# Moving the index-shift step of the summed weight chunks (half_idx) from GPSIMD to the scalar engine

A Trainium2 kernel in raw Bass, reviewed for correctness before it was run.

## The reference

~~~python
import numpy as np
import jax
import jax.numpy as jnp
def _softmax(x, axis=-1):
    return jax.nn.softmax(x, axis=axis)
def _gelu(x):
    return jax.nn.gelu(x, approximate=True)
def _silu(x):
    return jax.nn.silu(x)
def _sigmoid(x):
    return jax.nn.sigmoid(x)
def _layernorm(x, axis=-1, eps=1e-05):
    m = jnp.mean(x, axis=axis, keepdims=True)
    v = jnp.var(x, axis=axis, keepdims=True)
    return (x - m) / jnp.sqrt(v + eps)
def _scatter_add(tgt, idx, src, axis=0):
    return tgt.at[idx].add(src)
def _segment_sum(src, seg, n):
    return jax.ops.segment_sum(src, seg, n)
kernel_name = 'mk_adaln_d1_jaxref_r4_08cac4'
def setup_inputs(seed: int=0):
    np.random.seed(seed)
    _w = jnp.asarray
    def _L0_attn_setup():
        import jax, jax.numpy as jnp
        import numpy as np
        ROPE_DIM = 64
        GN_GROUPS = 32
        GN_CHANNELS = 512
        GN_EPS = 1e-05
        def rope_rotate(x):
            T = x.shape[-2]
            inv_freq = 1.0 / 10000.0 ** (jnp.arange(0, ROPE_DIM, 2, dtype=jnp.float32) / ROPE_DIM)
            freqs = jnp.arange(T, dtype=jnp.float32)[:, None] * inv_freq[None, :]
            freqs = jnp.repeat(freqs, 2, axis=-1)
            cos, sin = (jnp.cos(freqs), jnp.sin(freqs))
            xr = x[..., :ROPE_DIM]
            x1, x2 = (xr[..., 0::2], xr[..., 1::2])
            rot = jnp.stack((-x2, x1), axis=-1).reshape(xr.shape)
            xr = xr * cos + rot * sin
            return jnp.concatenate([xr, x[..., ROPE_DIM:]], axis=-1)
        def group_norm_rows(x2d, weight, bias):
            N, Cc = x2d.shape
            xg = x2d.reshape(N, GN_GROUPS, Cc // GN_GROUPS)
            mu = xg.mean(-1, keepdims=True)
            var = xg.var(-1, keepdims=True)
            xn = ((xg - mu) * jax.lax.rsqrt(var + GN_EPS)).reshape(N, Cc)
            return xn * weight + bias
        def _reference_tuple_inner(X, S_n, W_Q, hh_b, gn_weight, gn_bias):
            B, T, _ = X.shape
            Q = jax.nn.relu(rope_rotate(X @ W_Q))
            H = jnp.tanh(Q + hh_b)
            C = H.shape[-1]
            out = group_norm_rows(H.reshape(-1, C), gn_weight, gn_bias).reshape(B, T, C)
            out = jnp.swapaxes(out, -2, -1).reshape(B, T, C)
            return (out, S_n)
        key = jax.random.key(seed)
        ks = jax.random.split(key, 4)
        B, T, I, C = (2, 1024, 512, 512)
        X = jax.random.normal(ks[0], (B, T, I), dtype=jnp.float32)
        S_n = jnp.zeros((B, C), dtype=jnp.float32)
        W_Q = jax.random.normal(ks[1], (I, C), dtype=jnp.float32) / I
        hh_b = jax.random.normal(ks[2], (C,), dtype=jnp.float32) * 0.02
        gn_weight = jnp.ones((C,), dtype=jnp.float32)
        gn_bias = jnp.zeros((C,), dtype=jnp.float32)
        return {'X': X, 'S_n': S_n, 'W_Q': W_Q, 'hh_b': hh_b, 'gn_weight': gn_weight, 'gn_bias': gn_bias}
    _L0_attn_in = _L0_attn_setup()
    def _L0_ffn_setup():
        import jax, jax.numpy as jnp
        import numpy as np
        HIDDEN = 512
        INTER = 1376
        LUT_SIZE = 16
        def _ghost_linear(x, idx, lut):
            w = lut[idx]
            return jnp.einsum('bsh,oh->bso', x, w)
        key = jax.random.key(seed)
        k_x, k_lut, k_g, k_u, k_d = jax.random.split(key, 5)
        x = jax.random.normal(k_x, (2, 1024, HIDDEN), dtype=jnp.float32)
        lut = jax.random.normal(k_lut, (LUT_SIZE,), dtype=jnp.float32) * 0.02
        gate_idx = jax.random.randint(k_g, (INTER, HIDDEN), 0, LUT_SIZE, dtype=jnp.int32)
        up_idx = jax.random.randint(k_u, (INTER, HIDDEN), 0, LUT_SIZE, dtype=jnp.int32)
        down_idx = jax.random.randint(k_d, (HIDDEN, INTER), 0, LUT_SIZE, dtype=jnp.int32)
        return {'x': x, 'lut': lut, 'gate_idx': gate_idx, 'up_idx': up_idx, 'down_idx': down_idx}
    _L0_ffn_in = _L0_ffn_setup()
    _L0_c = _w((lambda *s: np.random.randn(*s).astype(np.float32) * 0.05)(2, 512))
    _L0_wmod = _w((lambda *s: np.random.randn(*s).astype(np.float32) * 0.05)(512, 6 * 512) * 512 ** (-0.5))
    _d = {'L0_attn_X': _L0_attn_in['X'], 'L0_attn_S_n': _L0_attn_in['S_n'], 'L0_attn_W_Q': _L0_attn_in['W_Q'], 'L0_attn_hh_b': _L0_attn_in['hh_b'], 'L0_attn_gn_weight': _L0_attn_in['gn_weight'], 'L0_attn_gn_bias': _L0_attn_in['gn_bias'], 'L0_ffn_lut': _L0_ffn_in['lut'], 'L0_ffn_gate_idx': _L0_ffn_in['gate_idx'], 'L0_ffn_up_idx': _L0_ffn_in['up_idx'], 'L0_ffn_down_idx': _L0_ffn_in['down_idx'], 'L0_c': _L0_c, 'L0_wmod': _L0_wmod}
    _x0 = _d['L0_attn_X']
    _d['L0_attn_X'] = jax.random.normal(jax.random.fold_in(jax.random.key(seed), 1), (2, 2048, 512), dtype=_x0.dtype)
    del _x0
    return _d
def reference(L0_attn_X, L0_attn_S_n, L0_attn_W_Q, L0_attn_hh_b, L0_attn_gn_weight, L0_attn_gn_bias, L0_ffn_lut, L0_ffn_gate_idx, L0_ffn_up_idx, L0_ffn_down_idx, L0_c, L0_wmod):
    def _L0_attn_ref(X, S_n, W_Q, hh_b, gn_weight, gn_bias):
        import jax, jax.numpy as jnp
        import numpy as np
        ROPE_DIM = 64
        GN_GROUPS = 32
        GN_CHANNELS = 512
        GN_EPS = 1e-05
        def rope_rotate(x):
            T = x.shape[-2]
            inv_freq = 1.0 / 10000.0 ** (jnp.arange(0, ROPE_DIM, 2, dtype=jnp.float32) / ROPE_DIM)
            freqs = jnp.arange(T, dtype=jnp.float32)[:, None] * inv_freq[None, :]
            freqs = jnp.repeat(freqs, 2, axis=-1)
            cos, sin = (jnp.cos(freqs), jnp.sin(freqs))
            xr = x[..., :ROPE_DIM]
            x1, x2 = (xr[..., 0::2], xr[..., 1::2])
            rot = jnp.stack((-x2, x1), axis=-1).reshape(xr.shape)
            xr = xr * cos + rot * sin
            return jnp.concatenate([xr, x[..., ROPE_DIM:]], axis=-1)
        def group_norm_rows(x2d, weight, bias):
            N, Cc = x2d.shape
            xg = x2d.reshape(N, GN_GROUPS, Cc // GN_GROUPS)
            mu = xg.mean(-1, keepdims=True)
            var = xg.var(-1, keepdims=True)
            xn = ((xg - mu) * jax.lax.rsqrt(var + GN_EPS)).reshape(N, Cc)
            return xn * weight + bias
        def _reference_tuple_inner(X, S_n, W_Q, hh_b, gn_weight, gn_bias):
            B, T, _ = X.shape
            Q = jax.nn.relu(rope_rotate(X @ W_Q))
            H = jnp.tanh(Q + hh_b)
            C = H.shape[-1]
            out = group_norm_rows(H.reshape(-1, C), gn_weight, gn_bias).reshape(B, T, C)
            out = jnp.swapaxes(out, -2, -1).reshape(B, T, C)
            return (out, S_n)
        return _reference_tuple_inner(X, S_n, W_Q, hh_b, gn_weight, gn_bias)[0]
    def _L0_ffn_ref(x, lut, gate_idx, up_idx, down_idx):
        import jax, jax.numpy as jnp
        import numpy as np
        HIDDEN = 512
        INTER = 1376
        LUT_SIZE = 16
        def _ghost_linear(x, idx, lut):
            w = lut[idx]
            return jnp.einsum('bsh,oh->bso', x, w)
        gate = _ghost_linear(x, gate_idx, lut)
        up = _ghost_linear(x, up_idx, lut)
        h = jax.nn.silu(gate) * up
        return _ghost_linear(h, down_idx, lut)
    x = L0_attn_X
    mod = (_silu(L0_c) @ L0_wmod).reshape(L0_c.shape[0], 6, 1, -1)
    sa, ca, ga, sb, cb, gb = (mod[:, 0], mod[:, 1], mod[:, 2], mod[:, 3], mod[:, 4], mod[:, 5])
    ga = (2 * (ga >= 0) - 1) * jnp.maximum(jnp.abs(ga), 0.25)
    gb = (2 * (gb >= 0) - 1) * jnp.maximum(jnp.abs(gb), 0.25)
    h = _layernorm(x, axis=-1) * (1 + ca) + sa
    x = x + ga * _L0_attn_ref(h, L0_attn_S_n, L0_attn_W_Q, L0_attn_hh_b, L0_attn_gn_weight, L0_attn_gn_bias)
    h = _layernorm(x, axis=-1) * (1 + cb) + sb
    x = x + gb * _L0_ffn_ref(h, L0_ffn_lut, L0_ffn_gate_idx, L0_ffn_up_idx, L0_ffn_down_idx)
    return x
_drawn_inputs = setup_inputs
def setup_inputs(seed=0):
    import zlib
    import numpy as np
    out = dict(_drawn_inputs(seed))
    spreads = {'L0_attn_S_n': (0.0, 0.1),
     'L0_attn_gn_weight': (1.0, 0.2),
     'L0_attn_gn_bias': (0.0, 0.341)}
    factors = {}
    for name, (base, spread) in spreads.items():
        noise = np.random.default_rng([zlib.crc32(name.encode()), seed]).standard_normal(out[name].shape)
        drawn = base * np.exp(spread * noise) if base else spread * noise
        out[name] = jnp.asarray(drawn.astype(out[name].dtype))
    for name, factor in factors.items():
        out[name] = (out[name] * factor).astype(out[name].dtype)
    return out
~~~

## The kernel before

This version passed the check below.

Parts that the change does not touch are left out, as marked.

~~~python
from contextlib import ExitStack, contextmanager
import numpy as np
import concourse.bass as bass
from concourse import mybir
F32 = mybir.dt.float32
F16 = mybir.dt.float16
I32 = mybir.dt.int32
ALU = mybir.AluOpType
ACT = mybir.ActivationFunctionType
AX = mybir.AxisListType.X
RMAX = bass.bass_isa.ReduceOp.max
P = 128
BATCH, T, C = 2, 2048, 512
BLK = 512
A = BLK // P
K = C // P
NB = T // BLK
F = 1376
J = -(-F // P)
F_LAST = F - (J - 1) * P
GRP, GSZ = 32, 16
ROPE = 64
S = 2
G = BATCH * NB // S
LUT = 16
EPS = 1e-5
RSQRT_SEED = float(0x5F3759DF)
EXP1 = float(1 << 23)
SA, CA, GA, SB, CB, GB = range(6)
NCH = 3 * J
AHEAD = 4
SUMMED = AHEAD * NB + 6
POOL_PAIRS = 2
V, HALF = LUT // 2, P // 2
SPLIT = ((0, 0), (0, 1), (1, 0))
class Steps:
# ... lines 37 to 47 left out
    def loop(self, first, end, per):
# ... lines 49 to 53 left out
        self.base, self.n = start + (end - first) * per, 0
def reach(eng, sem, value):
    if not isinstance(value, int) or value > 0:
        eng.wait_ge(sem, value)
def build(nc, x, wq, hh_b, gn_w, gn_b, lut, idx, c_t, wmod, cos, sin, out):
    x2_dram = nc.dram_tensor("x2_dram", (BATCH, NB, P, A * C), F32, kind="Internal").ap()
    bias_dram = nc.dram_tensor("bias_dram", (BATCH, P, K * C), F32, kind="Internal").ap()
# ... lines 61 to 63 left out
    with ExitStack() as ctx:
        def sb(name, shape, dt):
            return ctx.enter_context(nc.sbuf_tensor(name, shape, dt))
        def sem(name):
            return ctx.enter_context(nc.semaphore(name))
        w_all = sb("w_all", [P, 2 * NCH * BLK], F16)
        W = [w_all[:, h * NCH * BLK:(h + 1) * NCH * BLK] for h in range(2)]
        MOD_AT = (0, 8, NCH, 16, NCH + 16, NCH + 24)
        DIAG_AT = 24
# ... lines 73 to 78 left out
        H = work[:, 0:A * C].rearrange("p (a n) -> p a n", a=A)
        hq_all = work[:, A * C:2 * A * C].bitcast(F16)
        hq = [hq_all[:, h * K * BLK:(h + 1) * K * BLK].rearrange("p (k n) -> p k n", k=K) for h in range(2)]
        R = [sb(f"R{i}", [P, A * C], F32) for i in range(2)]
# ... lines 83 to 85 left out
        WQ = [sb(f"WQ{h}", [P, K, C], F16) for h in range(2)]
# ... lines 87 to 101 left out
        esel = sb("esel", [P, P // 2], F32)
        shift = sb("shift", [P, 1], F32)
        lutD = sb("lutD", [P, LUT // 2], F32)
        st = sb("st", [P, A, 6], F32)
# ... lines 106 to 110 left out
        ps = ctx.enter_context(nc.psum_tensor("ps", [P, 8 * BLK], F32))
        def bank(i):
            return ps[:, i * BLK:(i + 1) * BLK]
        GU, TB, QY = (0, 1, 2, 3), (4, 5), (6, 7)
        def part(t, i):
            return t[:, i * BLK:(i + 1) * BLK]
        onehot = [hid[i][:, 0:LUT * BLK].rearrange("p (v h n) -> p v h n", v=V, h=2) for i in range(2)]
        idx_sum = [hid[i][:, LUT * BLK:(LUT + 4) * BLK].bitcast(I32).rearrange("p (h n) -> p h n", h=2)
                   for i in range(2)]
        idx16 = [hid[i][:, (LUT + 4) * BLK:(LUT + 6) * BLK].rearrange("p (h n) -> p h n", h=2) for i in range(2)]
        bias_rows = [h2[b].rearrange("p s k n -> p (s k n)").bitcast(F32) for b in range(BATCH)]
        idx_sel = [h32[:, i].bitcast(I32) for i in range(2)]
# ... lines 123 to 125 left out
        (c_wqmax, c_wqall, c_sq, c_isq, c_s, c_is, c_sh, c_kappa, c_kappa2, c_e, c_tmp) = \
            (col[:, i:i + 1] for i in range(11))
        def idx_loaded(w, par):
            if isinstance(w, int) and w < SUMMED:
                return 16 * (w - par) + 32
            return 8 * (w - par) + 16 + 8 * SUMMED
        x_in = sem("x_in"); x_in_h = sem("x_in_h"); rows_in = [sem("rows_in0"), sem("rows_in1")]
        wq_in = sem("wq_in"); const_in = sem("const_in"); rope_in = sem("rope_in")
        mod_in = [sem(f"mod_in{s}") for s in range(6)]
        idx_in = [sem("idx_in0"), sem("idx_in1")]
        x2_out = sem("x2_out"); x2_rest = sem("x2_rest"); y_out = [sem("y_out0"), sem("y_out1")]
        id_zero = sem("id_zero"); id_ready = sem("id_ready"); wq_all = sem("wq_all")
# ... lines 138 to 145 left out
        g_ready = sem("g_ready"); gt_ready = sem("gt_ready"); x2_ready = sem("x2_ready")
        lut_split = sem("lut_split"); esel_ready = sem("esel_ready"); diag_ready = sem("diag_ready")
        idx_used = sem("idx_used"); idx16_ready = sem("idx16_ready")
        onehot_ready = sem("onehot_ready"); w_sum = sem("w_sum")
        bias_rows_ready = sem("bias_rows_ready"); bias_out = sem("bias_out"); rows_added = [sem("rows_added0"), sem("rows_added1")]
        bit_ready = sem("bit_ready"); w_hi = sem("w_hi"); pool_pairs = sem("pool_pairs")
# ... lines 152 to 156 left out
        SELECT_AFTER = [u * 7 // 4 for u in range(NCH - SUMMED)]
        LN_A = [0, 1, 2, 3, 8, 9, 10, 11]
        LN_B = [4, 5, 6, 7, 12, 13, 14, 15]
        R_A = [0, 1, 2, 3, 6, 7, 8, 9]
        R_D = [4, 5, 10, 11, 12, 13, 14, 15]
        @block.sync
        def _(sp):
            def load_x(src, m, tile=xa):
                reach(sp, xt_ready, K * m if tile is xa else 0)
                sp.dma_start(tile[:], src).then_inc(x_in if tile is xa else x_in_h, 16)
            def load_idx(w, par):
                if isinstance(w, int) and w < SUMMED:
                    reach(sp, idx16_ready, w - 1)
                    for d in range(2):
                        sp.dma_start(idx_sum[par][d * HALF:(d + 1) * HALF],
                                     idx[w].rearrange("(h p) n -> p h n", h=2)).then_inc(idx_in[par], 16)
                else:
                    reach(sp, idx_used, w - 1 - SUMMED)
                    sp.dma_start(idx_sel[par], idx[w] if isinstance(w, int) else
                                 idx[bass.ds(w, 1)].squeeze(0)).then_inc(idx_in[par], 16)
            def load_rows(r, src):
                sp.dma_start(R[r].rearrange("p (q n) -> p q n", q=A), src).then_inc(rows_in[r], 16)
# ... lines 179 to 201 left out
            for s in (SB, CB, GB):
                load_mod(s)
            for w in range(2, AHEAD):
                load_idx(w, w % 2)
            def store_bias(b):
                sp.wait_ge(bias_rows_ready, b + 1)
                sp.dma_start(bias_dram[b], bias_rows[b]).then_inc(bias_out, 16)
            for q in range(NB):
                if q == 0:
                    store_bias(0)
                if q + 1 < NB:
                    load_x(x_toks[0, q + 1], q + 1)
                    reach(sp, x2_out, 16 * q)
                    load_rows((q + 1) % 2, rows_of_block(0, q + 1))
                last = q == NB - 1
                for w in range(AHEAD * (q + 1), AHEAD * (q + 2) - last):
                    load_idx(w, w % 2)
                if last:
                    store_bias(1)
                if not last:
                    sp.wait_ge(x2_ready, K * (q + 1))
                    sp.dma_start(x2_of_block(0, q), R[q % 2].rearrange("p (q n) -> p q n", q=A)).then_inc(x2_out, 16)
                else:
                    for k in range(K):
                        sp.wait_ge(x2_ready, K * q + k + 1)
                        sp.dma_start(x2_rows[0, k][:, q], R[q % 2][:, k * C:(k + 1) * C]) \
                          .then_inc(x2_rest if k else x2_out, 16)
            sp.wait_ge(x2_out, 16 * NB)
            load_x(x2_rows[0, 0], LN_B[0])
            load_idx(AHEAD * (NB + 1) - 1, 1)
            sp.wait_ge(x2_rest, 16 * (K - 1))
            load_x(x2_rows[0, 1], LN_B[1], H)
            for w in range(AHEAD * (NB + 1), SUMMED):
                load_idx(w, w % 2)
            sp.wait_ge(lo_ready, K * (LN_B[1] + 1))
            for w in (SUMMED, SUMMED + 1):
                load_idx(w, w % 2)
            with sp.Fori(SUMMED // 2 + 1, NCH // 2) as i:
                for par in range(2):
                    load_idx(2 * i + par, par)
# ... lines 242 to 265 left out
            for g in range(G):
                if g == 0:
                    sp.wait_ge(w_built, NCH)
                    load_ffn_block(S)
                if g == 1:
                    for q in range(NB):
                        n = NB + q
                        if q == 0:
                            sp.wait_ge(y_out[R_A[n] % 2], 16 * A)
                            load_rows(R_A[n] % 2, rows_of_block(1, 0))
                        if q + 1 < NB:
                            load_x(x_toks[1, q + 1], LN_A[n] + 1)
                            if q == 0:
                                sp.wait_ge(y_out[R_A[n + 1] % 2], 16 * A)
                            reach(sp, x2_out, 16 * n)
                            load_rows(R_A[n + 1] % 2, rows_of_block(1, q + 1))
                        sp.wait_ge(x2_ready, K * (n + 1))
                        sp.dma_start(x2_of_block(1, q), R[R_A[n] % 2].rearrange("p (q n) -> p q n", q=A)) \
                          .then_inc(x2_out, 16)
                    sp.wait_ge(x2_out, 16 * BATCH * NB)
                    load_ffn_block(2 * S)
                for s in range(S):
                    load_down_rows(g, s)
                down_io(g)
            for r in range(2):
                sp.wait_ge(y_out[r], 16 * A * BATCH * NB // 2)
        @block.gpsimd
        def _(pool):
            nc.gpsimd.memset(ident[:], 0.0).then_inc(id_zero, 1)
            pool.wait_ge(id_zero, 1)
            nc.gpsimd.affine_select(out=ident[:], in_=ident[:], compare_op=ALU.not_equal, fill=1.0, base=0,
                                    pattern=[[-1, P]], channel_multiplier=1).then_inc(id_ready, 1)
            pool.wait_ge(id_ready, 1)
            nc.gpsimd.tensor_tensor(esel[:], ident[:, 0:HALF], ident[:, HALF:P], ALU.add).then_inc(esel_ready, 1)
            pool.wait_ge(esel_ready, 1)
            pool.wait_ge(lut_split, 1)
            for h in range(2):
                for v_ in range(V):
                    ins = nc.gpsimd.tensor_scalar(diag[:, v_, h * HALF:(h + 1) * HALF], esel[:],
                                                  lutQ[:, h, v_:v_ + 1], None, ALU.mult)
            ins.then_inc(diag_ready, 1)
            pool.wait_ge(wq_max, 1)
            nc.gpsimd.partition_all_reduce(c_wqall, c_wqmax, P, RMAX).then_inc(wq_all, 1)
            def split_lo(m, hi, lo):
                for k in range(K):
                    pool.wait_ge(hi_ready, K * m + k + 1)
                    nc.gpsimd.tensor_tensor(lo[:, k], h32[:, k % 2], hi[:, k], ALU.subtract).then_inc(lo_ready, 1)
            def half_idx(w, par):
                reach(pool, onehot_ready, w - 1)
                pool.wait_ge(idx_in[par], idx_loaded(w, par))
                nc.gpsimd.tensor_scalar(idx16[par], idx_sum[par], shift[:], None, ALU.add).then_inc(idx16_ready, 1)
            def some_pairs(w, par):
                pool.wait_ge(bit_ready, w - SUMMED + 1)
                pool.wait_ge(w_built, w - 1)
                for g in range(POOL_PAIRS):
                    ins = nc.gpsimd.tensor_scalar(pairs[par][g], bit[par], lutD[:, g:g + 1],
                                                  lutS[:, 2 * g:2 * g + 1], ALU.mult, ALU.add)
                ins.then_inc(pool_pairs, 1)
            def table_lo(w, par):
                pool.wait_ge(w_hi, w - SUMMED + 1)
                hi, lo = (W[h][:, bass.ds(w * BLK, BLK)] for h in range(2))
                nc.gpsimd.tensor_tensor(lo, pairs[par][0], hi, ALU.subtract).then_inc(w_built, 1)
            def add_bias_rows(n, b):
                r = R_A[n] % 2
                pool.wait_ge(rows_in[r], 16 * (R_A[n] // 2 + 1))
                pool.wait_ge(bias_out, 16 * (b + 1))
                nc.gpsimd.dma_start(R[r][:], bias_dram[b], accum_op=ALU.add).then_inc(rows_added[r], 16)
            half_idx(0, 0)
            half_idx(1, 1)
            split_lo(0, hq[0], hq[1])
            half_idx(2, 0)
            for q in range(NB - 1):
                w = AHEAD * q + AHEAD // 2
                half_idx(w + 1, 1)
                add_bias_rows(q, 0)
                half_idx(w + 2, 0)
                split_lo(q + 1, hq[0], hq[1])
                half_idx(w + 3, 1)
                half_idx(w + 4, 0)
            half_idx(AHEAD * NB - 1, 1)
            add_bias_rows(NB - 1, 0)
            for w in range(AHEAD * NB, SUMMED):
                half_idx(w, w % 2)
            split_lo(LN_B[0], h2[0][:, 0], h2[1][:, 0])
            split_lo(LN_B[1], h2[0][:, 1], h2[1][:, 1])
            some_pairs(SUMMED, SUMMED % 2)
            w = SUMMED
            for u in range(S * J):
                at = u * BLK
                pool.wait_ge(hid_hi_ready, u + 1)
                nc.gpsimd.tensor_tensor(hid[1][:, at:at + BLK], hd[:, u % S], hid[0][:, at:at + BLK],
                                        ALU.subtract).then_inc(hid_ready, 1)
                if u in SELECT_AFTER and w + 1 < NCH:
                    some_pairs(w + 1, (w + 1) % 2)
                if u in SELECT_AFTER:
                    table_lo(w, w % 2)
                    w += 1
            for g in range(G):
                if g == 1:
                    split_lo(LN_A[NB], hq[0], hq[1])
                    for n in range(NB, 2 * NB):
                        add_bias_rows(n, 1)
                        if n + 1 < 2 * NB:
                            split_lo(LN_A[n + 1], hq[0], hq[1])
                if g + 1 < G:
                    for s in range(S):
                        split_lo(LN_B[(g + 1) * S + s], h2[0][:, s], h2[1][:, s])
        @block.scalar
        def _(act):
            def norm(m, x_=xa):
                act.wait_ge(ln_stats, m + 1)
                for a in range(A):
                    ins = nc.scalar.activation(x_[:, a], x_[:, a], ACT.Identity,
                                               bias=ls[:, 3, a:a + 1], scale=ls[:, 2, a:a + 1])
                ins.then_inc(xn_ready, 1)
            def affine(m, scale, shift, b, dest, dest_free, banks=TB, halves=(0, 1)):
                for k2 in (2 * h for h in halves):
                    for k in (k2, k2 + 1):
                        act.wait_ge(xt_ready, K * m + k + 1)
                        reach(act, lo_ready, K * m + max(k - 1, 0))
                        nc.scalar.activation(h32[:, k % 2], bank(banks[k % len(banks)]), ACT.Identity,
                                             bias=vec[:, shift, k, b:b + 1], scale=vec[:, scale, k, b:b + 1]) \
                          .then_inc(h32_ready, 1)
                    for k in (k2, k2 + 1):
                        act.wait_ge(h32_ready, K * m + k + 1)
                        if k == 0:
                            dest_free()
                        nc.scalar.activation(dest[:, k], h32[:, k % 2], ACT.Copy).then_inc(hi_ready, 1)
            def tanh(n, a):
                act.wait_ge(pre_tanh, A * n + a + 1)
                nc.scalar.activation(H[:, a], H[:, a], ACT.Tanh, scale=c_isq).then_inc(tanh_ready, 1)
            def square(n, a):
                act.wait_ge(centered, A * n + a + 1)
                reach(act, sq_summed, A * n + max(a - 1, 0))
                nc.scalar.activation(sq[:, a % 2], H[:, a], ACT.Square).then_inc(squared, 1)
            def silu(g, j, s):
                u = (g * J + j) * S + s
                act.wait_ge(gu_ready, u + 1)
                reach(act, hd_ready, u - 1)
                nc.scalar.activation(sg[:, s], bank(GU[2 * s]), ACT.Silu, scale=c_is).then_inc(silu_ready, 1)
            def hid_hi(g, j, s):
                u = (g * J + j) * S + s
                act.wait_ge(hd_ready, u + 1)
                nc.scalar.activation(hid[0][:, bass.ds((j * S + s) * BLK, BLK)], hd[:, s], ACT.Copy) \
                  .then_inc(hid_hi_ready, 1)
            def summed_out(w, par):
                act.wait_ge(w_sum, w + 1)
                for half in range(2):
                    rows = slice(half * HALF, (half + 1) * HALF)
                    for h in range(2):
                        ins = nc.scalar.activation(W[h][rows, bass.ds(w * BLK, BLK)],
                                                   bank(GU[2 * par + half])[h * HALF:(h + 1) * HALF], ACT.Copy)
                ins.then_inc(w_built, 1)
            def pair_tables(w, par):
                act.wait_ge(bit_ready, w - SUMMED + 1)
                act.wait_ge(w_built, w - 1)
                for g in range(POOL_PAIRS, 8):
                    ins = nc.scalar.activation(pairs[par][g], bit[par], ACT.Identity,
                                               bias=lutS[:, 2 * g:2 * g + 1], scale=lutD[:, g:g + 1])
                ins.then_inc(pairs_ready, 1)
            act.wait_ge(const_in, 80)
            nc.scalar.activation(cT[:], cT[:], ACT.Silu).then_inc(silu_c, 1)
            def make_bias(b):
                for k in range(K):
                    ins = nc.scalar.activation(bias_rows[b][:, k * C:(k + 1) * C], gaB[:, b], ACT.Copy,
                                               scale=gnb[:, k:k + 1])
                ins.then_inc(bias_rows_ready, 1)
            norm(0)
            act.wait_ge(vec_ready, 1)
            affine(0, CA, SA, 0, hq[0], lambda: None)
            act.wait_ge(row_ready, 1)
            make_bias(0)
            def attn_block(q, last):
                w = AHEAD * q
                tanh(q, 0); tanh(q, 1); square(q, 0); tanh(q, 2); square(q, 1)
                if not last:
                    norm(q + 1)
                tanh(q, 3)
                summed_out(w, 0)
                square(q, 2); square(q, 3)
                summed_out(w + 1, 1)
                if not last:
                    affine(q + 1, CA, SA, 0, hq[0], lambda: act.wait_ge(q_ready, A * q + A))
                summed_out(w + 2, 0)
                summed_out(w + 3, 1)
            with act.Fori(0, NB - 1) as q:
                attn_block(q, False)
            make_bias(1)
            attn_block(NB - 1, True)
            act.wait_ge(bias_out, 16 * BATCH)
            w = AHEAD * NB
            summed_out(w, 0)
            summed_out(w + 1, 1)
            act.wait_ge(vec_ready, 2)
            summed_out(w + 2, 0)
            norm(LN_B[0])
            affine(LN_B[0], CB, SB, 0, h2[0][:, 0], lambda: None)
            norm(LN_B[1], H)
            for h in range(2):
                affine(LN_B[1], CB, SB, 0, h2[0][:, 1], lambda: None, halves=(h,))
                summed_out(w + 3 + h, 1 - h)
            summed_out(w + 5, 1)
            silu(0, 0, 0)
            pair_tables(SUMMED, SUMMED % 2)
            w = SUMMED + 1
            for u in range(S * J):
                hid_hi(0, u // S, u % S)
                if u + 1 < S * J:
                    silu(0, (u + 1) // S, (u + 1) % S)
                if u in SELECT_AFTER and w < NCH:
                    pair_tables(w, w % 2)
                    w += 1
            def gate_units(g, first, end):
                with act.Fori(first, end) as j:
                    for s in range(S):
                        silu(g, j, s)
                        hid_hi(g, j, s)
            for g in range(G):
                if g == 1:
                    norm(LN_A[NB])
                    gate_units(g, 0, 1)
                    affine(LN_A[NB], CA, SA, 1, hq[0], lambda: None)
                    gate_units(g, 1, 2)
                    def attn_unit_silu(q, i):
                        silu(g, 2 + 2 * q + i // S, i % S)
                    def attn_unit_hi(q, i):
                        hid_hi(g, 2 + 2 * q + i // S, i % S)
                    def attn_block(q, last):
                        n, m = NB + q, LN_A[NB] + q
                        tanh(n, 0); tanh(n, 1); square(n, 0); tanh(n, 2); square(n, 1)
                        if not last:
                            norm(m + 1)
                        tanh(n, 3)
                        attn_unit_silu(q, 0)
                        square(n, 2)
                        attn_unit_silu(q, 1)
                        for h in range(2):
                            if not last:
                                affine(m + 1, CA, SA, 1, hq[0], lambda: act.wait_ge(q_ready, A * n + A), halves=(h,))
                            if h == 0:
                                square(n, 3)
                        attn_unit_hi(q, 0); attn_unit_hi(q, 1)
                        for i in range(2, 2 * S):
                            attn_unit_silu(q, i); attn_unit_hi(q, i)
                    with act.Fori(0, NB - 1) as q:
                        attn_block(q, False)
                    attn_block(NB - 1, True)
# ... lines 513 to 515 left out
                if g + 1 < G:
                    for s in range(S):
                        blk = (g + 1) * S + s
                        norm(LN_B[blk])
                        affine(LN_B[blk], CB, SB, blk // NB, h2[0][:, s], lambda: None, GU)
        @block.vector
        def _(dve):
# ... lines 523 to 525 left out
            def alone():
                v.memset(col[:, 15:16], 0.0)
            def rsqrt(x_, t_, y_, masks_par=None):
                steps.mark(v.tensor_scalar(y_.bitcast(I32), x_.bitcast(I32), -0.5, RSQRT_SEED, ALU.mult, ALU.add))
                for i in range(9):
                    if masks_par is not None and i < V:
                        entry_mask(masks_par, i)
                    steps.wait()
                    if i % 3 == 0:
                        ins = v.tensor_tensor(t_, y_, y_, ALU.mult)
                    elif i % 3 == 1:
                        ins = v.scalar_tensor_tensor(t_, t_, -0.5, x_, ALU.mult, ALU.mult)
                    else:
                        ins = v.scalar_tensor_tensor(y_, t_, 1.5, y_, ALU.add, ALU.mult)
                    steps.mark(ins)
                steps.wait()
            def stats(m, x_=xa):
                if x_ is xa:
                    late = not isinstance(m, int) or m > LN_B[1]
                    dve.wait_ge(x_in, 16 * m + (0 if late else 16))
                else:
                    dve.wait_ge(x_in_h, 16)
                for a in range(A):
# ... lines 549 to 553 left out
                step(ins)
                reach(dve, xn_ready, m)
                step(v.tensor_scalar(ls[:, 0], mv[:, :, 1], EPS, None, ALU.add))
                rsqrt(ls[:, 0], ls[:, 1], ls[:, 2])
                v.scalar_tensor_tensor(ls[:, 3], mv[:, :, 0], -1.0, ls[:, 2], ALU.mult, ALU.mult) \
                 .then_inc(ln_stats, 1)
            def rope_relu(n, q, a):
                reach(dve, pre_tanh, A * n + a)
                dve.wait_ge(q_ready, A * n + a + 1)
                Q = bank(QY[a % 2])
# ... lines 564 to 572 left out
                v.tensor_tensor(rot2[:, 0], rot2[:, 0], tmp2[:, 1], ALU.subtract)
                step(v.tensor_tensor(rot2[:, 1], rot2[:, 1], tmp2[:, 0], ALU.add))
                v.scalar_tensor_tensor(H[:, a, ROPE:], Q[:, ROPE:], 0.0, hhS[:, ROPE:], ALU.max, ALU.add) \
                 .then_inc(q_taken, 1)
                v.scalar_tensor_tensor(H[:, a, 0:ROPE], gs2[:, 0:ROPE], 0.0, hhS[:, 0:ROPE],
                                       ALU.max, ALU.add).then_inc(pre_tanh, 1)
            def center(n, a):
                dve.wait_ge(tanh_ready, A * n + a + 1)
                Hg = H[:, a].rearrange("p (g e) -> p g e", e=GSZ)
                sums = gs[:, 0, a * GRP:(a + 1) * GRP]
                step(v.tensor_reduce(sums, Hg, axis=AX, op=ALU.add))
                v.scalar_tensor_tensor(Hg, sums.unsqueeze(2).broadcast_to((P, GRP, GSZ)), -1.0 / GSZ, Hg,
                                       ALU.mult, ALU.add) \
                 .then_inc(centered, 1)
            def sum_squares(n, a):
                dve.wait_ge(squared, A * n + a + 1)
                v.tensor_reduce(gs[:, 1, a * GRP:(a + 1) * GRP], sq[:, a % 2].rearrange("p (g e) -> p g e", e=GSZ),
                                axis=AX, op=ALU.add).then_inc(sq_summed, 1)
            def group_scale(n, b, masks_par=None):
                dve.wait_ge(sq_summed, A * n + A)
                step(v.tensor_scalar(gs[:, 1], gs[:, 1], 1.0 / GSZ, EPS, ALU.mult, ALU.add))
                rsqrt(gs[:, 1], gs[:, 2], gs[:, 3], masks_par)
                r = gs[:, 3].rearrange("p (a g) -> p a g", a=A)
# ... lines 596 to 600 left out
            def residual(n, r):
                dve.wait_ge(rows_added[r], 16 * (n // 2 + 1))
                for k in range(K):
                    Rk = R[r][:, k * C:(k + 1) * C]
                    dve.wait_ge(gt_ready, K * n + k + 1)
                    v.scalar_tensor_tensor(Rk, bank(TB[k % 2]), gnw[:, k:k + 1], Rk, ALU.mult, ALU.add) \
                     .then_inc(x2_ready, 1)
            def masks(w, par):
# ... lines 609 to 611 left out
            def masks_free(w):
                reach(dve, w_sum, w - 1)
                dve.wait_ge(idx16_ready, w + 1)
            def entry_mask(par, v_):
                ins = v.tensor_scalar(onehot[par][:, v_], idx16[par], float(v_), None, ALU.is_equal)
                if v_ == V - 1:
                    ins.then_inc(onehot_ready, 1)
            def low_bit(w, par):
                dve.wait_ge(idx_in[par], idx_loaded(w, par))
                v.tensor_scalar(bit[par], idx_sel[par], 1, None, ALU.bitwise_and).then_inc(bit_ready, 1)
            def build_chunk(w, par, more=True):
                for i in range(3):
                    ins = v.tensor_scalar(mask[i], idx_sel[par], 2 << i, None, ALU.bitwise_and)
                ins.then_inc(idx_used, 1)
                if more:
                    low_bit(w + 1, 1 - par)
                dve.wait_ge(idx_used, w - SUMMED + 1)
                dve.wait_ge(pairs_ready, w - SUMMED + 1)
                dve.wait_ge(pool_pairs, w - SUMMED + 1)
                g = pairs[par]
                for level, span in ((0, 1), (1, 2), (2, 4)):
# ... lines 633 to 635 left out
                    step(ins)
                v.tensor_scalar(W[0][:, bass.ds(w * BLK, BLK)], g[0], 1.0, None, ALU.mult).then_inc(w_hi, 1)
            def hidden(g, j, s):
                u = (g * J + j) * S + s
                reach(dve, hid_ready, u - 1)
                dve.wait_ge(silu_ready, u + 1)
                v.scalar_tensor_tensor(hd[:, s], bank(GU[2 * s + 1]), c_kappa, sg[:, s], ALU.mult, ALU.mult) \
# ... lines 643 to 648 left out
            def down_out(g, s, q, b, par):
# ... lines 650 to 653 left out
                Rq = R[r][:, bass.ds(q * C, C)]
                v.tensor_tensor(Rq, hd[:, par], Rq, ALU.add).then_inc(o_ready, 1)
            dve.wait_ge(const_in, 80)
            gs2 = gs[:, 2]
            def magnitude(dst, src):
                step(v.tensor_scalar(dst.bitcast(I32), src.bitcast(I32), 0x7FFFFFFF, None, ALU.bitwise_and))
            def exponent(dst, src, lowest, highest):
                step(v.tensor_scalar(dst.bitcast(I32), src.bitcast(I32), 0x7F800000, None, ALU.bitwise_and))
                step(v.tensor_scalar(dst.bitcast(I32), dst.bitcast(I32), lowest * EXP1, highest * EXP1,
                                     ALU.max, ALU.min))
            def field(dst, src, times, plus):
                step(v.tensor_scalar(dst.bitcast(I32), src.bitcast(I32), float(times), plus * EXP1,
                                     ALU.mult, ALU.add))
            tmp16 = gs[:, 0, 0:LUT]
            magnitude(tmp16, lutS[:])
# ... lines 669 to 675 left out
            step(v.tensor_tensor(c_kappa2, c_is, c_tmp, ALU.mult))
            step(v.tensor_scalar(lutS[:], lutS[:], c_s, None, ALU.mult))
            lp = lutS.rearrange("p (g e) -> p e g", e=2)
            v.tensor_tensor(lutD[:], lp[:, 1], lp[:, 0], ALU.subtract)
            step(v.tensor_scalar(lut16[:], lutS[:], 1.0, None, ALU.mult))
            step(v.tensor_scalar(lutH[:, 0], lut16[:], 1.0, None, ALU.mult))
            step(v.tensor_tensor(lutH[:, 1], lutS[:], lutH[:, 0], ALU.subtract))
            for d in range(2):
                v.memset(shift[d * HALF:(d + 1) * HALF], -float(d * V))
                ins = v.tensor_copy(lutQ[d * HALF:(d + 1) * HALF], lutH[d * HALF:(d + 1) * HALF, :, d * V:(d + 1) * V])
            ins.then_inc(lut_split, 1)
            wq_f32 = hid[0][:, 0:2 * K * C].bitcast(F32)
            wq_s = hid[1][:, 0:2 * K * C].bitcast(F32)
# ... lines 689 to 695 left out
            field(c_isq, c_sq, -1, 254)
            v.tensor_scalar(hhS[:], hhS[:], c_sq, None, ALU.mult)
            step(v.tensor_scalar(wq_s, wq_f32, c_sq, None, ALU.mult))
            step(v.tensor_scalar(WQ[0].rearrange("p k n -> p (k n)"), wq_s, 1.0, None, ALU.mult))
            v.tensor_tensor(WQ[1].rearrange("p k n -> p (k n)"), wq_s, WQ[0].rearrange("p k n -> p (k n)"),
                            ALU.subtract).then_inc(wq_ready, 1)
            vps = bank(QY[1])[:, 0:5 * K * BATCH].rearrange("p (s k b) -> p s k b", s=5, k=K)
            gate_ps = bank(GU[3])[:, 0:5 * K * BATCH].rearrange("p (s k b) -> p s k b", s=5, k=K)
            def gate_of(dst, src, tmp, tmp2):
                v.tensor_scalar(tmp, src, 0.0, 2.0, ALU.is_ge, ALU.mult)
                magnitude(tmp2, src)
                step(v.tensor_scalar(tmp2, tmp2, 0.25, None, ALU.max))
                return v.scalar_tensor_tensor(dst, tmp, 1.0, tmp2, ALU.subtract, ALU.mult)
            dve.wait_ge(vec_mm, 1)
            v.tensor_copy(vec[:, SA], vps[:, SA])
            v.tensor_scalar(vec[:, CA], vps[:, CA], 1.0, None, ALU.add).then_inc(vec_ready, 1)
            dve.wait_ge(rope_in, 32)
            def gates_of_attn():
# ... lines 714 to 724 left out
            def scales_of_ffn():
                dve.wait_ge(vec_mm, 3)
                v.tensor_copy(vec[:, SB], vps[:, SB])
                v.tensor_scalar(vec[:, CB], vps[:, CB], 1.0, None, ALU.add).then_inc(vec_ready, 1)
            def attn_block(q, half, last):
                w = AHEAD * q
                masks(w + 1, 1)
                rope_relu(q, q, 0); rope_relu(q, q, 1); center(q, 0); rope_relu(q, q, 2); center(q, 1)
                if not last:
                    stats(q + 1)
                rope_relu(q, q, 3)
                sum_squares(q, 0); center(q, 2); sum_squares(q, 1); center(q, 3)
                if not last:
                    masks(w + 2, 0)
                sum_squares(q, 2); sum_squares(q, 3)
                if last:
                    group_scale(q, 0)
                    masks(w + 2, 0)
# ... lines 743 to 781 left out
            for g in range(G):
                b = g * S // NB
                if g == 1:
# ... lines 785 to 788 left out
                    def attn_lo(q, i):
                        hid_lo(g, 2 + 2 * q + i // S, i % S)
                    def attn_block(q, half, last):
                        n, m = NB + q, LN_A[NB] + q
                        rope_relu(n, q, 0); rope_relu(n, q, 1); center(n, 0); rope_relu(n, q, 2); center(n, 1)
# ... lines 794 to 820 left out
        def _(pe):
# ... lines 822 to 853 left out
            def sum_chunk(w, par, first=False):
                pe.wait_ge(onehot_ready, w + 1)
                reach(pe, w_built, w if first else w - 1)
                for half in range(2):
# ... lines 858 to 910 left out
            pe.wait_ge(diag_ready, 1)
            def attn_block(q, last=False, scales=False):
                w = AHEAD * q
                project(q, q, 0)
# ... lines 915 to 940 left out
            sum_chunk(w + 5, 1)
            pe.wait_ge(w_built, SUMMED)
            for g in range(G):
                if g == 0:
# ... lines 945 to 954 left out
                if g == 1:
# ... lines 956 to 959 left out
                    gate_up(g, 1, 1)
                    def attn_block(q, last):
                        n, m = NB + q, LN_A[NB] + q
                        project(n, m, A * S * g)
# ... lines 964 to 988 left out
_INS = {"x": "L0_attn_X", "wq": "L0_attn_W_Q", "hh_b": "L0_attn_hh_b", "lut": "L0_ffn_lut", "wmod": "L0_wmod"}
# ... lines 990 to 1004 left out
def kernel(**inputs):
# ... lines 1006 to 1014 left out
    aps = {k: nc.dram_tensor(f"{k}_dram", v.shape, mybir.dt.from_np(v.dtype), kind="ExternalInput").ap()
           for k, v in a.items()}
    out = nc.dram_tensor("out_dram", (BATCH, T, C), F32, kind="ExternalOutput").ap()
# ... lines 1018 to 1021 left out
~~~

## The change

For the first SUMMED weight chunks, each index tile must be shifted per partition half and converted to fp16 before the vector engine builds its one-hot masks. The change takes this step off GPSIMD, which also does the low-part subtractions and issues the accumulating bias DMAs, and makes it a ScalarE Identity activation with `shift` as its per-partition bias. The calls are spread among the tanh, square, affine and evacuation work of each attention block, so that each chunk's indices are ready before its masks are wanted. A wait on `lut_split` orders the first use of `shift` on the new engine.

~~~diff
--- before.py
+++ after.py
@@ -309,12 +309,8 @@
             def split_lo(m, hi, lo):
                 for k in range(K):
                     pool.wait_ge(hi_ready, K * m + k + 1)
                     nc.gpsimd.tensor_tensor(lo[:, k], h32[:, k % 2], hi[:, k], ALU.subtract).then_inc(lo_ready, 1)
-            def half_idx(w, par):
-                reach(pool, onehot_ready, w - 1)
-                pool.wait_ge(idx_in[par], idx_loaded(w, par))
-                nc.gpsimd.tensor_scalar(idx16[par], idx_sum[par], shift[:], None, ALU.add).then_inc(idx16_ready, 1)
             def some_pairs(w, par):
                 pool.wait_ge(bit_ready, w - SUMMED + 1)
                 pool.wait_ge(w_built, w - 1)
                 for g in range(POOL_PAIRS):
@@ -329,24 +325,13 @@
                 r = R_A[n] % 2
                 pool.wait_ge(rows_in[r], 16 * (R_A[n] // 2 + 1))
                 pool.wait_ge(bias_out, 16 * (b + 1))
                 nc.gpsimd.dma_start(R[r][:], bias_dram[b], accum_op=ALU.add).then_inc(rows_added[r], 16)
-            half_idx(0, 0)
-            half_idx(1, 1)
             split_lo(0, hq[0], hq[1])
-            half_idx(2, 0)
             for q in range(NB - 1):
-                w = AHEAD * q + AHEAD // 2
-                half_idx(w + 1, 1)
                 add_bias_rows(q, 0)
-                half_idx(w + 2, 0)
                 split_lo(q + 1, hq[0], hq[1])
-                half_idx(w + 3, 1)
-                half_idx(w + 4, 0)
-            half_idx(AHEAD * NB - 1, 1)
             add_bias_rows(NB - 1, 0)
-            for w in range(AHEAD * NB, SUMMED):
-                half_idx(w, w % 2)
             split_lo(LN_B[0], h2[0][:, 0], h2[1][:, 0])
             split_lo(LN_B[1], h2[0][:, 1], h2[1][:, 1])
             some_pairs(SUMMED, SUMMED % 2)
             w = SUMMED
@@ -407,8 +392,12 @@
                 u = (g * J + j) * S + s
                 act.wait_ge(hd_ready, u + 1)
                 nc.scalar.activation(hid[0][:, bass.ds((j * S + s) * BLK, BLK)], hd[:, s], ACT.Copy) \
                   .then_inc(hid_hi_ready, 1)
+            def half_idx(w, par):
+                reach(act, onehot_ready, w - 1)
+                act.wait_ge(idx_in[par], idx_loaded(w, par))
+                nc.scalar.activation(idx16[par], idx_sum[par], ACT.Identity, bias=shift[:]).then_inc(idx16_ready, 1)
             def summed_out(w, par):
                 act.wait_ge(w_sum, w + 1)
                 for half in range(2):
                     rows = slice(half * HALF, (half + 1) * HALF)
@@ -429,34 +418,51 @@
                 for k in range(K):
                     ins = nc.scalar.activation(bias_rows[b][:, k * C:(k + 1) * C], gaB[:, b], ACT.Copy,
                                                scale=gnb[:, k:k + 1])
                 ins.then_inc(bias_rows_ready, 1)
+            act.wait_ge(lut_split, 1)
+            half_idx(0, 0)
+            half_idx(1, 1)
             norm(0)
             act.wait_ge(vec_ready, 1)
             affine(0, CA, SA, 0, hq[0], lambda: None)
             act.wait_ge(row_ready, 1)
             make_bias(0)
+            half_idx(2, 0)
             def attn_block(q, last):
                 w = AHEAD * q
-                tanh(q, 0); tanh(q, 1); square(q, 0); tanh(q, 2); square(q, 1)
+                tanh(q, 0)
+                half_idx(w + 3, 1)
+                tanh(q, 1); square(q, 0); tanh(q, 2); square(q, 1)
                 if not last:
                     norm(q + 1)
                 tanh(q, 3)
                 summed_out(w, 0)
                 square(q, 2); square(q, 3)
+                if not last:
+                    half_idx(w + 4, 0)
                 summed_out(w + 1, 1)
                 if not last:
                     affine(q + 1, CA, SA, 0, hq[0], lambda: act.wait_ge(q_ready, A * q + A))
+                    half_idx(w + 5, 1)
+                else:
+                    half_idx(w + 4, 0)
                 summed_out(w + 2, 0)
+                if last:
+                    half_idx(w + 5, 1)
                 summed_out(w + 3, 1)
+                half_idx(w + 6, 0)
             with act.Fori(0, NB - 1) as q:
                 attn_block(q, False)
             make_bias(1)
             attn_block(NB - 1, True)
             act.wait_ge(bias_out, 16 * BATCH)
             w = AHEAD * NB
+            half_idx(w + 3, 1)
             summed_out(w, 0)
+            half_idx(w + 4, 0)
             summed_out(w + 1, 1)
+            half_idx(w + 5, 1)
             act.wait_ge(vec_ready, 2)
             summed_out(w + 2, 0)
             norm(LN_B[0])
             affine(LN_B[0], CB, SB, 0, h2[0][:, 0], lambda: None)
~~~

## The check

The check is the build for the chip, then a run in the instruction-level simulator with its race detector on. The run must end, and the outputs must be finite and agree with the reference within bounds. The ways it can end:

A. it passes
B. a data race: two accesses to the same memory (SBUF, PSUM or DRAM) that nothing orders, a PSUM bank conflict among them
C. a semaphore race: a wait that different increments can meet, or an increment or clear that is not ordered with a wait and can change what the wait sees
D. deadlock or hang: instructions wait on each other for ever, whether the build finds the cycle, the simulator stops, or the run times out
E. NaN or inf turns up in an output or on the way
F. wrong values: finite, but they differ from the reference by more than the check allows
G. a read of memory that was never written or still holds another tile's data, or an access out of bounds
H. the build refuses the kernel: no space, an operand or instruction that the hardware rules do not allow, or a check of the builder such as low-precision accumulation
I. the chip stops the program with an error

## The review, before the run

**Call count and parity (safe).** ACT issues chunks 0, 1, 2, then `w+3..w+6` with `w = 4q`. That gives 3–6, 7–10 and 11–14 in the loop, 15–18 in the last block, then 19, 20, 21. This makes 22 = SUMMED increments of `idx16_ready`, in order, and every `par` equals w mod 2.

**`shift` (safe).** DVE writes both halves before the instruction that increments `lut_split`. ACT now has `act.wait_ge(lut_split, 1)`. `silu_c` is signalled before that wait, so the modulation path is not held up.

**`idx16` and `idx_sum` reuse (safe).**
- Overwriting `idx16[par]` waits for `onehot_ready >= w-1`.
- SP reloads `idx_sum` only after `idx16_ready >= w-1`.
- DVE reads after `idx16_ready >= w+1`.
- These relations do not depend on which engine runs the step.

**Operands and numerics (safe).** The input is an int32 view, the output is fp16, and the bias is a [P,1] fp32 column. The values are small integers, so Identity with bias is exact enough for `is_equal`.

**`idx_in` waits (least trust).** `half_idx` calls `idx_loaded(w, par)`, which chooses its formula by Python type:

`if isinstance(w, int) and w < SUMMED: return 16 * (w - par) + 32`, otherwise `8 * (w - par) + 16 + 8 * SUMMED`.

The second formula belongs to the selected chunks, which use one DMA each. On GPSIMD the calls for chunks 3 to 14 came from `for q in range(NB - 1)`, so `w` was an int. On ACT the calls sit inside `with act.Fori(0, NB - 1) as q`, where `q` is a runtime loop value and `w = AHEAD * q` is an expression. Other code confirms that such values are not ints. `load_idx` uses `idx[bass.ds(w, 1)]` for them, and `reach` and `stats` test for the same case. The loop calls therefore take the wrong formula:

| chunk | wait emitted | correct wait |
|---|---|---|
| 3 (par 1) | 8·2+16+176 = 208 | 64 |
| 4 (par 0) | 224 | 96 |
| 7 (par 1) | 240 | 128 |
| 11 (par 1) | 272 | 192 |

The emitted value is too high for every chunk in the loop; the two formulas meet only at w − par = 20. The error is thus an over-wait and does not allow an early read.

**Can `idx_in[1]` reach 208 in trip 0?** Each summed chunk adds 32 to its semaphore. Chunks 1 and 3 bring `idx_in[1]` to 64, and 208 needs the odd chunks through 13.
- SP gates each load with `reach(sp, idx16_ready, w - 1)`.
- ACT has done chunks 0, 1 and 2, so `idx16_ready` is 3.
- SP passes `load_idx(4, 0)`, which needs 3, and stops at `load_idx(5, 1)`, which needs 4.
- The fourth increment is the very instruction ACT is waiting to issue.

ACT waits on SP's loads, and SP waits on ACT's `idx16_ready`. DVE then stalls in `center(q, 1)`, because `tanh(q, 1)` follows the stuck call, and PE and GPSIMD run dry behind it. No other engine increments `idx_in` or `idx16_ready`.

The straight-line calls (0–2, the last block with `q = NB - 1`, and 19–21) have int `w` and get correct thresholds. Only the loop body is wrong, and its first trip is enough to stop the kernel.

**Before the stall.** Chunks 0–2 run with correct waits, and no new unordered access was found there. The build should accept the kernel: register-valued waits are already used, and Identity with a [P,1] bias already appears in `affine`.

Chances: A 3%, B 2%, C 2%, D 89%, E 0.5%, F 1%, G 0.5%, H 1.5%, I 0.5%.

Forecast: D.

## The result

The version deadlocked.

~~~text
DeadlockException: Deadlock detected!
simulate(): machine quiescent with 22 timeline(s) still parked — deadlock:
  core 0 I-2156: parked on SemWait { wait: SyncWait { sync_type: semaphore, id: 139, ant_name: Some("tanh_ready"), wait_mode: sem_ge_imm, wait_value: Some(2), wait_reg: None }, receive_overhead_ns: 7 }
  core 0 I-2158: parked on DeviceAcquire { device: Engine { engine: DVE, component: WAIT_STAGE }, role: OTHER, parts: DeviceParts { mask: 65535, mode: 0 } }
  core 0 I-2160: parked on DeviceAcquire { device: Engine { engine: DVE, component: WAIT_STAGE }, role: OTHER, parts: DeviceParts { mask: 65535, mode: 0 } }
  core 0 I-2161: parked on DeviceAcquire { device: Engine { engine: DVE, component: WAIT_STAGE }, role: OTHER, parts: DeviceParts { mask: 65535, mode: 0 } }
  core 0 I-2162: parked on DeviceAcquire { device: Engine { engine: DVE, component: WAIT_STAGE }, role: OTHER, parts: DeviceParts { mask: 65535, mode: 0 } }
  core 0 I-2163: parked on DeviceAcquire { device: Engine { engine: DVE, component: WAIT_STAGE }, role: OTHER, parts: DeviceParts { mask: 65535, mode: 0 } }
  core 0 I-2165: parked on DeviceAcquire { device: Engine { engine: DVE, component: WAIT_STAGE }, role: OTHER, parts: DeviceParts { mask: 65535, mode: 0 } }
  core 0 I-2166: parked on DeviceAcquire { device: Engine { engine: DVE, component: WAIT_STAGE }, role: OTHER, parts: DeviceParts { mask: 65535, mode: 0 } }
  core 0 I-2167: parked on DeviceAcquire { device: Engine { engine: DVE, component: WAIT_STAGE }, role: OTHER, parts: DeviceParts { mask: 65535, mode: 0 } }
  core 0 I-4739: parked on SemWait { wait: SyncWait { sync_type: semaphore, id: 131, ant_name: Some("xn_ready"), wait_mode: sem_ge_reg, wait_value: None, wait_reg: Some("PE_tmp_4735") }, receive_overhead_ns: 12 }
  core 0 I-620: parked on SemWait { wait: SyncWait { sync_type: semaphore, id: 134, ant_name: Some("hi_ready"), wait_mode: sem_ge_imm, wait_value: Some(5), wait_reg: None }, receive_overhead_ns: 35 }
  core 0 I-622: parked on DeviceAcquire { device: Engine { engine: Pool, component: WAIT_STAGE }, role: OTHER, parts: DeviceParts { mask: 65535, mode: 0 } }
  core 0 I-624: parked on DeviceAcquire { device: Engine { engine: Pool, component: WAIT_STAGE }, role: OTHER, parts: DeviceParts { mask: 65535, mode: 0 } }
  core 0 I-626: parked on DeviceAcquire { device: Engine { engine: Pool, component: WAIT_STAGE }, role: OTHER, parts: DeviceParts { mask: 65535, mode: 0 } }
  core 0 I-628: parked on DeviceAcquire { device: Engine { engine: Pool, c
~~~

## The repair

A later version passed the same check. Against the failing version:

~~~diff
--- before.py
+++ after.py
@@ -389,19 +389,19 @@
                 reach(act, hd_ready, u - 1)
                 nc.scalar.activation(sg[:, s], bank(GU[2 * s]), ACT.Silu, scale=c_is).then_inc(silu_ready, 1)
             def hid_hi(g, j, s):
                 u = (g * J + j) * S + s
                 act.wait_ge(hd_ready, u + 1)
                 nc.scalar.activation(hid[0][:, bass.ds((j * S + s) * BLK, BLK)], hd[:, s], ACT.Copy) \
                   .then_inc(hid_hi_ready, 1)
             def half_idx(w, par):
                 reach(act, onehot_ready, w - 1)
-                act.wait_ge(idx_in[par], idx_loaded(w, par))
+                act.wait_ge(idx_in[par], (w - par) * 16 + 32)
                 nc.scalar.activation(idx16[par], idx_sum[par], ACT.Identity, bias=shift[:]).then_inc(idx16_ready, 1)
             def summed_out(w, par):
                 act.wait_ge(w_sum, w + 1)
                 for half in range(2):
                     rows = slice(half * HALF, (half + 1) * HALF)
                     for h in range(2):
                         ins = nc.scalar.activation(W[h][rows, bass.ds(w * BLK, BLK)],
                                                    bank(GU[2 * par + half])[h * HALF:(h + 1) * HALF], ACT.Copy)
                 ins.then_inc(w_built, 1)
~~~

## Why

The fault is the threshold line in `half_idx`, `act.wait_ge(idx_in[par], idx_loaded(w, par))`, together with the new place it is called from. `idx_loaded` chooses its formula by Python type: `if isinstance(w, int) and w < SUMMED:` returns `16 * (w - par) + 32`. Any other `w` gets `8 * (w - par) + 16 + 8 * SUMMED`, which counts the later chunks that arrive with one DMA each.

On GPSIMD the calls for chunks 3 to 14 came from `for q in range(NB - 1)`, so `w` was an int. On ScalarE they come from `with act.Fori(0, NB - 1) as q:`, where `w = AHEAD * q` is a runtime expression. The type test fails and the wrong branch is emitted. With SUMMED = 22, the first loop call, `half_idx(w + 3, 1)` in the first trip, is for chunk 3. It waits for 8·2 + 16 + 176 = 208, where 64 is right.

Code order on the two engines:

- **SP** loads chunks 0 to 3, each adding 2 × 16 = 32. Chunks 1 and 3 bring `idx_in[1]` to 64. It may issue chunk 4, whose gate is `idx16_ready` ≥ 3. `load_idx(5, 1)` then waits for `idx16_ready` ≥ 4 before its DMAs.
- **ScalarE** has issued `half_idx` for chunks 0, 1 and 2, so `idx16_ready` is 3. The fourth increment belongs to the activation that follows the 208 wait.

Reaching 208 takes seven odd chunks, that is, loads through chunk 13. ScalarE waits for DMAs that stand behind SP's wait, and SP waits for the increment that stands behind ScalarE's wait.

The other wait in that call, `onehot_ready` ≥ 2, is not the block. DVE is already parked past `masks(w + 1, 1)`, which comes before `center(q, 1)` in its block.

The message fits:

- `tanh_ready` with value 2 is `center(0, 1)`. `tanh(q, 0)` has run, and `tanh(q, 1)` stands behind the stuck call.
- `hi_ready` with value 5 is K·1 + 1, the first wait of `split_lo(1, ...)` on Pool. It needs the `affine(q + 1, ...)` later in the same ScalarE trip.
- PE waits on `xn_ready` by register, which fits the missing `norm(q + 1)`. The register's value is not printed.

The repair is one line: `act.wait_ge(idx_in[par], (w - par) * 16 + 32)`. It removes the type test from this path and applies the two-DMA count to ints and loop values alike. Every chunk passed to `half_idx` is below 22, so the formula is always the right one: (w − par)/2 + 1 chunks of that parity, at 32 each. The first trip now waits for 64, which the loaded chunks supply. This cures the fault and weakens no ordering, since the value is exactly the count at which chunk `w` has landed. The diff contains nothing else. `idx_loaded` stays as it was for `low_bit`.

The printed message breaks off before any ScalarE or SP entry. The stuck wait itself is therefore derived from the code and from the repair, not read from the tool.

## On a chip

The same stall would be expected on a chip, because the wait needs increments that can only follow it; the Trainium skill's "Debugging Trainium Hangs" lists unsatisfiable semaphore waits as a cause of hangs, and the execute would end at the timeout. This rests on the code's arithmetic and that page; it was not run on a chip.

## The review in hindsight

The review was right in letter and cause. The deciding step was asking what type `w` has on the new engine: "On ACT the calls sit inside `with act.Fori(0, NB - 1) as q`, where `q` is a runtime loop value". It then computed 208 against 64 for chunk 3.

It did not stop at an over-wait, which alone need not hang. It checked whether 208 could be reached and found SP held at `load_idx(5, 1)` by the `idx16_ready` increment that ScalarE had not yet issued. Its forecast that DVE would stall in `center(q, 1)` matches the `tanh_ready` value of 2 in the message.

The repair changes exactly the line it named as least trusted. No flaw in it bears on the result.

## What to carry to other kernels

When a helper moves from a Python loop to a runtime loop, look for every `isinstance(..., int)` in what it calls, because a loop value can silently take the other branch. Recompute the emitted wait for the first trip with numbers and compare it with the increments that have been issued by then. A wait that is too high can do more than cost time: if the missing increments come from an engine that is gated by the waiter's own later increment, the kernel deadlocks.
